# A change to a kernel

A Trainium2 kernel in raw Bass. Each change is traced through the code before it is run; then its result is given, and at the end why.

## The inputs

From the reference program:

~~~python
kernel_name = 'mk_macaron_d1_jaxref_r8_b0f5b7'
~~~

The reference program's inputs, by name, type and shape:

~~~text
L0_attn_x: float32 [16, 256, 128]
L0_attn_W_attn: float32 [128, 384]
L0_attn_b_attn: float32 [384]
L0_attn_W_proj: float32 [128, 128]
L0_attn_b_proj: float32 [128]
L0_ffn_Wg: float32 [16, 128]
L0_ffn_bg: float32 [16]
L0_ffn_Wgu: float32 [16, 128, 256]
L0_ffn_bgu: float32 [16, 256]
L0_ffn_Wd: float32 [16, 128, 128]
L0_ffn_bd: float32 [16, 128]
~~~

## The kernel

This version passes the check below. Parts that the changes do not touch are left out, as marked.

~~~python
from contextlib import ExitStack
import numpy as np
import concourse.bass as bass
from concourse import mybir
F32 = mybir.dt.float32
F32R = mybir.dt.float32r
BF16 = mybir.dt.bfloat16
I32 = mybir.dt.int32
U32 = mybir.dt.uint32
ALU = mybir.AluOpType
ACT = mybir.ActivationFunctionType
AX = mybir.AxisListType
P = 128
B, T, C = 16, 256, 128
N = B * T
NT = N // P
# ... lines 17 to 23 stand in the diff
QSIDE = NQ // SIDES
TSIDE = NT // SIDES
REGION = N // SIDES + P
TILES = TSIDE * TOPK + E
TABW = 2 * TILES
LAST = C - 1
UNROLL = 8
# ... lines 31 to 41 left out
GRP = 4
QT = T // P
HALF = P // 2
PARTS = HALF // D
QUARTER = P // 4
MAXP = 2
# ... lines 48 to 54 stand in the diff
K_Z, K_MQ, K_MK = 338, 466, 594
K_SEL = K_MK + 2 * P
K_EW = K_SEL + 2 * P
# ... lines 58 to 80 left out
class Chain:
# ... lines 82 to 87 left out
    def wait(self, value=None):
        self.eng.wait_ge(self.sem, self.count + self.turns if value is None else value)
# ... lines 90 to 96 left out
def build_block(nc, x, w_g, g_last, w_gu, up_last, w_d, b_d, attn_last, b_proj, w_attn, w_proj, konst, out):
    ctx = ExitStack()
    with ctx:
# ... lines 100 to 103 left out
        banks = ctx.enter_context(nc.psum_tensor("banks", [P, 8, 512], F32))
        bank = [banks[:, i, :] for i in range(8)]
# ... lines 106 to 138 left out
        mask = sb("mask", [P, NT, E], BF16)
# ... lines 140 to 186 left out
        maxima = sb("maxima", [P, 2, QT, P])
        maxima_b = maxima.rearrange("p s t w -> p (s t w)").bitcast(BF16).rearrange("p (s t w two) -> p s t w two", s=2, t=QT, two=2)[:, :, :, :, 1]
        by_rows = [m.rearrange("p s t (r w) -> p s t r w", r=2) for m in (maxima, maxima_b)]
        mT = sb("mT", [P, 2, QT * P], BF16)
        pT = sb("pT", [P, 2, 3 * GRP * P])
        w_tile = pT.rearrange("p a w -> p (a w)").rearrange("p (u w) -> p u w", u=UNROLL)
        ysum = sb("ysum", [P, QT * 2 * P])
        rsum = sb("rsum", [P, QT * H])
        yn = sb("yn", [P, QT * C])
        yT = sb("yT", [P, QT * P])
# ... lines 197 to 202 left out
        def merged(f, q):
            return f == 1 and q < MERGED
        def rows_of(f, q):
            at = NT * C + q * QUAD * C if f == 0 else SLOTS * QT * GRP * VW + 3 * GRP * P + q * QUAD * C
# ... lines 207 to 209 left out
        def before(q):
            return q + q // QSIDE
        def xnT_of(f, q):
            return xT.rearrange("p a c -> p (a c)") if merged(f, q) else xnT[:, q % 2, :]
# ... lines 214 to 234 stand in the diff
        s_wexp = sem("s_wexp")
        s_x = [sem(f"s_x{i}") for i in range(NQ)]
# ... lines 237 to 245 left out
        s_xnT = sem("s_xnT")
# ... lines 247 to 270 left out
        s_got = [sem(f"s_got{i}") for i in range(NQ)]
# ... lines 272 to 275 left out
        s_read = sem("s_read")
# ... lines 277 to 295 left out
        a_s_late = sem("a_s_late")
        a_s_low = sem("a_s_low")
        a_st_low = sem("a_st_low")
        a_max = sem("a_max")
        a_mTp = sem("a_mTp")
        a_mT = sem("a_mT")
        a_st = sem("a_st")
        a_exp = sem("a_exp")
        a_pv = sem("a_pv")
# ... lines 305 to 318 left out
        def stack_pair(sp, turn, half):
            x = turn * 2 + half
            first = isinstance(x, int)
            scored = None if first else sp.snap(x * 8 - 8)
            for which in range(2):
                sp.wait_ge(a_low[which], x + 1)
                if which == 0 and not first:
                    sp.wait_ge(a_st, scored)
# ... lines 327 to 344 left out
        def _(sp):
# ... lines 346 to 372 left out
            def load(p, t, k, rows):
                beyond_first(sp, s_xTp, p * PAIRS + (t * DUOS + (k + 1 - DUOS)))
                for i in range(2):
                    u = 2 * k + i
                    sp.dma_start(xt[:, u, :], rows_dram[bass.ds(rows[k % 2 * 2 + i], P), :]).then_inc(s_xt[u], 16)
            def load_turn(p, t):
                for k in range(DUOS):
                    if k % 2 == 0:
                        rows = registers(nc, sp, tab[0:1, p % SIDES, bass.ds(t * UNROLL + (TILES + 2 * k), 4)], SIDES * E * REGION)
# ... lines 382 to 390 left out
            for f in range(2):
                first, second = 2 * f, 2 * f + 1
# ... lines 393 to 412 left out
            sp.wait_ge(s_out, 16 * NQ)
        @block.gpsimd
        def _(pool):
# ... lines 416 to 419 left out
            nc.gpsimd.memset(xs[:, 0:QT, :], 0.0).then_inc(s_asetup, 1)
# ... lines 421 to 434 left out
            def gather_pair(x, those, paces):
                if x % QSIDE == 0 and those[0] == 0:
                    stored(x // QSIDE)
                if x > 0 and those[0] == 0:
                    pool.wait_ge(a_comb, x)
                gather(x, a_yg, a_got, those, paces)
# ... lines 441 to 453 left out
            def low_parts_in(n):
                return n + 3
# ... lines 456 to 467 left out
            def root(f, group, lo, hi):
                pool.wait_ge(s_veps, f * len(GROUPS) + group + 1)
                ts = slice(lo * QUAD, hi * QUAD)
                nc.gpsimd.tensor_tensor(rstd[:, ts], veps[:, ts], neghalf[:, ts], ALU.pow).then_inc(s_rstd, 1)
                if f == 1 and lo < MERGED:
                    pool.wait_ge(s_rstd, len(GROUPS) + group + 1)
                    nc.gpsimd.tensor_tensor(shift[:, ts], less[:, ts], rstd[:, ts], ALU.mult).then_inc(s_moved, 1)
            def scatter(f, those, paces=None):
                for j in those:
                    q, c = j // (QUAD * TOPK), j
                    if j % (QUAD * TOPK) == 0:
                        pool.wait_ge(s_pos, f * NQ + q + 1)
                    if paces is not None:
                        pool.wait_ge(*paces[j - those[0]])
                    pool.indirect_dma_start(
                        out=rows_dram, out_offset=bass.IndirectOffsetOnAxis(ap=posi[:, c:c + 1], axis=0),
                        in_=rows_of(f, q)[:, j // TOPK % QUAD, :], in_offset=None).then_inc(s_scat[q // QSIDE], 16)
            def of_quads(lo, hi):
                return range(lo * QUAD * TOPK, hi * QUAD * TOPK)
            for f in range(2):
                if f == 0:
                    for group, (lo, hi) in enumerate(GROUPS[:-1]):
                        root(0, group, lo, hi)
                    scatter(0, range(0, 3))
                    root(0, len(GROUPS) - 1, *GROUPS[-1])
                    by_router = [pace for q in range(1, NQ) for pace in [(s_logit, q + 1)] * 2 + [(s_rank, q + 1)] * 3]
                    by_pairs = [pace for k in range(1, PAIRS) for pace in [(s_xTp, k)] + [(s_y, k - 3)] * (k in (5, 9, 13, 17))]
                    scatter(0, range(3, 64), by_router + by_pairs[0:61 - len(by_router)])
# ... lines 496 to 503 left out
                    every = range(QUAD * TOPK)
                    of_first = [(s_y, PAIRS + 2 + j) for j in every]
                    of_second = [(s_y, PAIRS + 10 + j + j // 4 * 2) for j in every]
                    gather_pair(0, every, of_first)
                    combine(0)
                    gather_pair(1, every[0:4], of_second)
                    root_of_pair(0)
                    gather_pair(1, every[4:8], of_second)
# ... lines 512 to 521 stand in the diff
                            weigh(x + 1)
                        pool.wait_ge(a_max, low_parts_in(u))
# ... lines 524 to 553 stand in the diff
                            stored(SIDES + q // QSIDE)
                        paces = [(s_y, 3 * PAIRS + 4 + (q * QUAD * TOPK + j) * 2 // 3) for j in range(QUAD * TOPK)] if q < QSIDE else None
                        gather(q, last_results[:, q * QUAD * TOPK:(q + 1) * QUAD * TOPK, :], s_got[q], range(QUAD * TOPK), paces)
        def attention_scalar(act, normalise_rows, router):
            def evac_xT(x, at=7):
                act.wait_ge(a_Tp, x + 1)
                nc.scalar.activation(xaT[:, :], bank[at][:, :], ACT.Identity).then_inc(a_xT, 1)
            def high(which, x, at=7):
                act.wait_ge(a_made[which], x + 1)
                beyond_first(act, a_spread[which], x * 48)
                nc.scalar.activation(parts[which][:, 0, :], bank[at][:, :], ACT.Identity).then_inc(a_high[which], 1)
            def evac_v(x, half, at=7):
                act.wait_ge(a_v, x + 1)
                to = vz_pairs[:, half * 4 * QT * GRP:(half + 1) * 4 * QT * GRP, 0:3:2, 0:D]
                nc.scalar.activation(to, bank[at][:, :].rearrange("p (a j d) -> p a j d", j=2, d=D), ACT.Identity).then_inc(a_vs, 1)
            def evac_max(t, s):
                n = t * UNITS + s
                act.wait_ge(a_mTp, n + 1)
                beyond_first(act, a_st, n - 1)
                nc.scalar.activation(mT[:, s % 2, :], bank[0][:, 0:QT * P], ACT.Identity, scale=-1.0).then_inc(a_mT, 1)
            def exp(t, s):
                n = t * UNITS + s
                act.wait_ge(a_st, n + 1)
                nc.scalar.activation(pT[:, s % 2, :],
                                     banks[:, 3:6, :].rearrange("p a q -> p (a q)"), ACT.Exp, scale=SCALE).then_inc(a_exp, 1)
            def evac_sums(b):
                act.wait_ge(a_pv, (b + 1) * GRP)
                act.wait_ge(a_ytok, b + 1)
                nc.scalar.activation(ysum[:, :], bank[6][:, :], ACT.Identity).then_inc(a_ysum, 1)
            def evac_y_channels(b):
                act.wait_ge(a_ych, b + 2)
                nc.scalar.activation(yT[:, :], bank[7][:, 0:QT * P], ACT.Identity).then_inc(a_yT, 1)
            def first_pair(p, t, k):
# ... lines 587 to 599 left out
            def unit(t, s):
# ... lines 601 to 610 left out
                if steps.x is not None:
                    evac_xT(steps.x)
                if steps.project is not None:
                    evac_y_channels(steps.project)
                if steps.normalise is not None:
                    normalise(steps.normalise)
                normalise_rows(t, s)
                exp(t, s)
                if steps.sums is not None:
                    evac_sums(steps.sums)
                router(t, s)
            def normalise(x):
                act.wait_ge(a_moved, x - 1)
                act.wait_ge(a_Tp, x)
                for i in range(QUAD):
                    last = nc.scalar.activation(xa[:, i, 0:LAST], xr[:, x * QUAD + i, 0:LAST], ACT.Identity, bias=a_shift[:, i:i + 1], scale=a_rs[:, i:i + 1])
                last.then_inc(a_xn, 1)
            def units():
                evac_max(0, 0)
                attention_units(unit)
                evac_sums(B - 1)
                evac_y_channels(B - 1)
            return first_pair, units
        @block.scalar
        def _(act):
            act.dma_start(wg[:, :], w_g).then_inc(s_const, 16)
            act.dma_start(wg_last[:, :], g_last.partition_broadcast(P)).then_inc(s_const, 16)
            def evac_xn(f, q):
                act.wait_ge(s_xnTp, f * NQ + q + 1)
                if merged(f, q):
                    act.wait_ge(s_logit, f * NQ + q)
                elif q >= 2:
# ... lines 643 to 656 stand in the diff
                if f == 0:
                    first_pair, units = attention_scalar(act, normalise_rows, router)
                else:
                    units()
                def weigh_tokens():
                    act.wait_ge(s_mask, (f + 1) * NQ)
                    nc.scalar.activation(wts[:, 0, :], gap[:, :], ACT.Sigmoid).then_inc(s_wts, 1)
                    nc.scalar.activation(wts[:, 1, :], gap[:, :], ACT.Sigmoid, scale=-1.0).then_inc(s_wts, 1)
                def last_groups(p, t, k):
                    if p == SIDES:
                        at = t * DUOS + k
                        if at == 0:
                            evac_xn(1, MERGED)
                        if at == 4:
                            evac_xn(1, MERGED + 1)
                if f == 0:
                    for q in range(NQ):
# ... lines 674 to 689 left out
                def evac_x(p, t, k):
                    act.wait_ge(s_xTp, p * PAIRS + (t * DUOS + (k + 1)))
                    nc.scalar.activation(xT[:, k % 2, :], bank[k % 2][:, 0:2 * P], ACT.Identity).then_inc(s_xT, 1)
# ... lines 693 to 702 left out
        def attention_vector(dve, ch, router, in_tiles):
# ... lines 704 to 708 left out
            def stats(x):
                dve.wait_ge(a_comb, x + 1)
                ch.mark(nc.vector.memset(spare[:, :], 0.0))
                for i in range(QUAD):
                    ch.mark(nc.vector.bn_stats(a_st6[:, i, :], row(x, i)))
                settle()
                for i in range(QUAD):
                    ch.mark(nc.vector.bn_aggr(a_mv[:, i, :], a_st6[:, i, :]))
                ch.wait()
                nc.vector.tensor_scalar(a_less[:, :], a_mv[:, :, 0], -1.0, None, ALU.mult)
                nc.vector.tensor_scalar(a_ve[:, :], a_mv[:, :, 1], EPS, None, ALU.add).then_inc(a_veps, 1)
            def normalise(x):
                dve.wait_ge(a_rstd, x + 1)
                beyond_first(dve, a_Tp, x)
                if isinstance(x, int) and x == 0:
                    nc.vector.memset(xa[:, :, LAST:C], 1.0)
                for i in range(QUAD):
                    last = nc.vector.tensor_scalar(xa[:, i, 0:LAST], row(x, i)[:, 0:LAST], a_mv[:, i, 0:1], a_rs[:, i:i + 1], ALU.subtract, ALU.mult)
                last.then_inc(a_xn, 1)
            def split_rest(which, x, at=7):
                dve.wait_ge(a_high[which], x + 1)
                beyond_first(dve, a_low[which], x)
                nc.vector.tensor_tensor(rest[which][:, :], bank[at][:, :], parts[which][:, 0, :], ALU.subtract).then_inc(a_rest[which], 1)
# ... lines 732 to 736 left out
            def late_max(t, s):
                n = t * UNITS + s
                dve.wait_ge(a_s_late, n + 1)
# ... lines 740 to 742 left out
            def early_max(t, s):
# ... lines 744 to 747 left out
                dve.wait_ge(a_read, (n + 1) * QT * GRP)
                full, high = (of[:, n % 2, :, :, 0:2] for of in by_rows)
                nc.vector.tensor_tensor(by_rows[1][:, n % 2, :, :, 2:4], full, high, ALU.subtract).then_inc(a_max, 1)
# ... lines 751 to 757 left out
            def add_attention(b):
                dve.wait_ge(a_proj, b + 2)
                rows = xs[:, bass.ds((b + 1) * QT, QT), :].rearrange("p n c -> p (n c)")
                nc.vector.tensor_tensor(rows, bank[7][:, 0:QT * C], rows, ALU.add).then_inc(a_x2, 1)
# ... lines 762 to 768 left out
            def first_pair(p, t, k):
# ... lines 770 to 776 left out
                if (t, k) == (TURNS - 2, 1):
                    stats(0)
                if (t, k) == (TURNS - 2, 2):
                    normalise(0)
# ... lines 781 to 784 left out
                if (t, k) == (TURNS, 0):
                    stats(1)
                if (t, k) == (TURNS, 1):
                    normalise(1)
# ... lines 789 to 797 stand in the diff
                    split_rest(1, steps.k)
                if steps.divide is not None:
# ... lines 800 to 802 left out
                if steps.add is not None:
                    add_attention(steps.add)
                if steps.combine is not None:
                    stats(steps.combine)
                router(t, s, False)
            def units():
# ... lines 809 to 812 left out
                divide(B - 1)
                add_attention(B - 1)
            return first_pair, units
        @block.vector
        def _(dve):
# ... lines 818 to 825 left out
            for f in range(2):
                def stats(q):
                    if f == 0:
                        dve.wait_ge(s_x[q], 16)
                    else:
                        dve.wait_ge(a_x2, 2 * q + 3)
                    for t in range(QUAD * q, QUAD * q + QUAD):
                        ch.mark(nc.vector.bn_stats(st6[:, t, :], xr[:, t, :]))
                    ch.wait()
                    for t in range(QUAD * q, QUAD * q + QUAD):
                        ch.mark(nc.vector.bn_aggr(mv[:, t, :], st6[:, t, :]))
                def variances(q0, q1):
                    ch.wait()
                    ts = slice(QUAD * q0, QUAD * q1)
                    if f == 1:
                        nc.vector.tensor_scalar(less[:, ts], mv[:, ts, 0], -1.0, None, ALU.mult)
                    nc.vector.tensor_scalar(veps[:, ts], mv[:, ts, 1], EPS, None, ALU.add).then_inc(s_veps, 1)
                def normalise(q):
                    if f == 1 and q == NQ - 1:
                        nc.vector.memset(last_row[:, :, LAST:C], 1.0)
                    dve.wait_ge(s_rstd, len(GROUPS) + group_of(q) + 1 if f == 1 else root_of(q) + 1)
                    for t in range(QUAD * q, QUAD * q + QUAD):
                        last = nc.vector.tensor_scalar(rows_of(f, q)[:, t - QUAD * q, 0:LAST], xr[:, t, 0:LAST], mv[:, t, 0:1], rstd[:, t:t + 1],
                                                       ALU.subtract, ALU.mult)
                    last.then_inc(s_xn, 1)
                reads = {}
                def read(q, what, ins):
                    if merged(f, q):
                        ins.then_inc(s_read, 1)
# ... lines 855 to 857 left out
                def after_read(q, what):
                    if merged(f, q):
                        dve.wait_ge(s_read, reads[what, q])
                    else:
                        ch.wait()
# ... lines 863 to 869 stand in the diff
                        ch.mark(nc.vector.max(mx[:, QUAD * q + i, :], lg[:, q, i, :]))
                    ch.wait()
# ... lines 872 to 877 stand in the diff
                    ch.mark(nc.vector.tensor_tensor(
                        oh[:, ts, :, :].rearrange("p n k e -> p (n k) e"),
                        kc[:, K_E:K_E + E].unsqueeze(1).to_broadcast([P, QUAD * TOPK, E]),
                        mif[:, ts, :].rearrange("p n k -> p (n k)").unsqueeze(2).to_broadcast([P, QUAD * TOPK, E]), ALU.is_equal))
                    ch.wait()
                    ch.mark(nc.vector.tensor_tensor(mask[:, ts, :], oh[:, ts, 0, :], oh[:, ts, 1, :], ALU.add))
                    ch.wait()
# ... lines 885 to 890 stand in the diff
                                                             kc[:, K_BASE + q // QSIDE * E:K_BASE + (q // QSIDE + 1) * E].unsqueeze(1).to_broadcast([P, QUAD, E]), ALU.add))
                def positions(q):
                    after_read(q, "ranks")
                    for k in range(TOPK):
                        ch.mark(nc.vector.tensor_tensor(
                            rsel[:, q, :, :].rearrange("p (n k) e -> p n k e", k=TOPK)[:, :, k, :],
                            oh[:, QUAD * q:QUAD * q + QUAD, k, :], rank[:, q, :, :], ALU.mult))
                    ch.wait()
                    cs = slice(QUAD * TOPK * q, QUAD * TOPK * (q + 1))
                    ch.mark(nc.vector.tensor_reduce(posf[:, cs], rsel[:, q, :, :], AX.X, ALU.add))
                    ch.wait()
                    nc.vector.tensor_copy(posi[:, cs], posf[:, cs]).then_inc(s_pos, 1)
                def split_biases():
# ... lines 904 to 908 left out
                    ch.mark(nc.vector.tensor_copy(bias_mid[:, :], bias_in[:, :]))
                    ch.wait()
# ... lines 911 to 942 stand in the diff
                        reads[what, p] = len(reads) + 1
                    else:
                        ch.mark(ins)
                def after_counted(p, what):
                    if p == SIDES:
                        dve.wait_ge(s_read, reads[what, p])
                    else:
                        ch.wait()
                def table_counts(p):
                    base = K_BASE + p % SIDES * E
                    dve.wait_ge(s_count, p + 1)
                    counted(p, "tokens", nc.vector.tensor_tensor(delta[:, p % SIDES, :], counts_bank(p)[:, P:P + E], kc[:, base:base + E], ALU.add))
                    counted(p, "counts", nc.vector.tensor_scalar(cnt[:, :], counts_bank(p)[0:E, 0:P], 1.0 / P, (P - 1.0) / P - 0.5 + 0.5 / P, ALU.mult, ALU.add))
                    after_counted(p, "counts")
                    ch.mark(nc.vector.tensor_scalar(cntr[:, :], cnt[:, :], ROUND, None, ALU.add))
                    ch.wait()
                    nc.vector.tensor_scalar(ntile[:, :], cntr[:, :], -ROUND, None, ALU.add).then_inc(s_ntile, 1)
                def table_rest(p):
                    dve.wait_ge(s_cum, p + 1)
                    counted(p, "sums", nc.vector.tensor_copy(cum[:, :], cum_bank(p)))
                    after_counted(p, "sums")
                    ch.mark(nc.vector.scalar_tensor_tensor(out=delta[:, p % SIDES, :], in0=cum[:, 0:E], scalar=float(P),
                                                           in1=delta[:, p % SIDES, :], op0=ALU.mult, op1=ALU.subtract))
                    ch.mark(nc.vector.tensor_scalar(below[:, :], cum[:, :], kc[:, K_ROW:K_ROW + 1], None, ALU.is_le))
                    ch.wait()
                    ch.mark(nc.vector.tensor_tensor(hot[:, :], below[:, E:2 * E], below[:, 0:E], ALU.subtract))
                    ch.mark(nc.vector.tensor_scalar(rowof[:, :], delta[:, p % SIDES, :], -1.0, kc[:, K_ROW128:K_ROW128 + 1], ALU.mult, ALU.add))
                    ch.wait()
                    ch.mark(nc.vector.tensor_tensor(tmp2[:, 0, :], hot[:, :], kc[:, K_EW:K_EW + E], ALU.mult))
                    ch.mark(nc.vector.tensor_tensor(tmp2[:, 1, :], hot[:, :], rowof[:, :], ALU.mult))
                    ch.wait()
                    ch.mark(nc.vector.tensor_reduce(tabf[:, :], tmp2[:, :, :], AX.X, ALU.add))
                    ch.wait()
                    beyond_first(dve, s_tab, 32 * p)
                    nc.vector.tensor_copy(tabc[:, :], tabf[:, :]).then_inc(s_table, 1)
# ... lines 978 to 998 left out
                if f == 0:
                    first_pair, units = attention_vector(dve, ch, router, in_tiles)
# ... lines 1001 to 1060 left out
                def last_groups(p, t, k):
# ... lines 1062 to 1064 left out
                    if at == 1:
                        read_logits(MERGED)
                        top2(MERGED)
                    if at == 2:
                        normalise(MERGED + 1)
                    if at == 4:
                        read_ranks(MERGED)
                        positions(MERGED)
                    if at == 6:
                        read_logits(MERGED + 1)
                        top2(MERGED + 1)
                    if at == 8:
                        read_ranks(MERGED + 1)
                        positions(MERGED + 1)
                    if at == 9:
                        table_counts(3)
                    if at == 11:
                        table_rest(3)
# ... lines 1083 to 1086 left out
                expert_passes(dve, f, (2, gate), (4, evac_y), chain=(ch, 2), hook=first_pair if f == 0 else last_groups)
# ... lines 1088 to 1090 left out
                for q in range(NQ):
                    dve.wait_ge(s_got[q], 16 * QUAD * TOPK)
                    for k in range(TOPK):
                        for t in range(q * QUAD, (q + 1) * QUAD):
                            ins = nc.vector.scalar_tensor_tensor(out=xr[:, t, :], in0=last_results[:, t * TOPK + k, :],
                                                                 scalar=wts[:, k, t:t + 1], in1=xr[:, t, :], op0=ALU.mult, op1=ALU.add)
                            if k < TOPK - 1:
                                ch.mark(ins)
# ... lines 1099 to 1105 stand in the diff
                    last = nc.tensor.transpose(bank[at][:, i * P:(i + 1) * P], xa[:, i, :], ident)
                last.then_inc(a_Tp, 1)
            def project(which, x, at=7):
                if which == 0:
                    pe.wait_ge(a_xT, x + 1)
                nc.tensor.matmul(bank[at][:, :], w_in[:, which * C:(which + 1) * C], xaT[:, :], start=True, stop=True).then_inc(a_made[which], 1)
            def values(x, at=7):
                for i in range(QUAD):
                    for h in range(2):
                        last = nc.tensor.matmul(bank[at][h * HALF:(h + 1) * HALF, i * C:(i + 1) * C], xaT[:, i * P + h * HALF:i * P + (h + 1) * HALF],
                                                w_in[:, 2 * C:3 * C], start=i == 0, stop=i == QUAD - 1)
                last.then_inc(a_v, 1)
            def slot_of(s, g):
                return s % GRP ^ g % 2
            def head(s, g):
                v, j = s // GRP, slot_of(s, g)
                r = j % 2 * HALF
                return slice(r, r + HALF), v // 2, 2 * g + j // 2, v % 2 * T
            def late_scores(t, s):
                n, v, j = t * UNITS + s, s // GRP, s % GRP
                if j == 0 and v % 2 == 0:
                    pe.wait_ge(a_stack[v // 2], (t + 1) * 32)
                beyond_first(pe, a_read, n * QT * GRP - GRP)
                q, k = stack
                for g in (1, 0, 3, 2):
                    r, pair, m, o = head(s, g)
                    c = g // 2 * T
                    last = nc.tensor.matmul(bank[1 + g % 2][:, c:c + T], q[r, pair, m, o + P:o + T], k[r, pair, m, o:o + T],
                                            start=g // 2 == 0, stop=g // 2 == 1)
                last.then_inc(a_s_late, 1)
# ... lines 1136 to 1148 left out
            def max_T(t, s):
                n = t * UNITS + s
                pe.wait_ge(a_max, n + 1)
                for qt in range(QT):
                    last = nc.tensor.matmul(bank[0][:, qt * P:(qt + 1) * P], maxima_b[:, s % 2, qt, :], identb[:, :], start=True, stop=True)
                last.then_inc(a_mTp, 1)
            def weights(t, s, ahead):
# ... lines 1156 to 1158 left out
                pe.wait_ge(a_mT, n + 1)
# ... lines 1160 to 1169 left out
                def first_keys(g):
                    r, pair, m, o = head(s, g)
                    c = g // 2 * T
                    nc.tensor.matmul(bank[3 + g % 2][:, c:c + T], k[r, pair, m, o:o + P], q[r, pair, m, o:o + T], start=False, stop=False)
                def last_keys(g):
                    r, pair, m, o = head(s, g)
                    nc.tensor.matmul(bank[5][:, g * P:(g + 1) * P], k[r, pair, m, o + P:o + T], q[r, pair, m, o + P:o + T],
                                     start=False, stop=False)
                def first_mask(a, half):
                    r = maxima(a)
                    to = bank[3 + a].rearrange("p (g h k) -> p g h k", g=2, h=QT * 2)[:, :, half, :]
                    nc.tensor.matmul(to, mask_k[r, half, :], identb[r, r].unsqueeze(1).to_broadcast([HALF, 2, HALF]), start=False, stop=half == 1)
                def last_mask(a, half):
                    r = maxima(a)
                    to = bank[5].rearrange("p (g a h k) -> p g a h k", g=2, a=2, h=2)[:, :, a, half, :]
# ... lines 1185 to 1199 left out
                less_first(2)
                pe.wait_ge(a_st_low, n + 1)
                less_last(1)
# ... lines 1203 to 1208 stand in the diff
                last_keys(3)
                first_keys(0)
                last_mask(1, 0)
# ... lines 1212 to 1218 left out
                last_mask(1, 1).then_inc(a_st, 1)
            def weigh_values(t, s):
                n, v, j = t * UNITS + s, s // GRP, s % GRP
# ... lines 1222 to 1226 left out
                for kt in range(QT):
                    for g in range(GRP):
                        slot = slot_of(s, g)
                        at = slot // 2 * 6 * D + slot % 2 * 2 * D
                        of_head = vz[:, (v * QT + kt) * GRP + g, at:at + QUARTER]
                        c = slot // 2 * T
                        c0 = (g % 2 * 2 + g // 2) * T
                        w = pT[:, s % 2, c0:c0 + T] if kt == 0 else pT[:, s % 2, GRP * T + g * P:GRP * T + (g + 1) * P]
                        last = nc.tensor.matmul(bank[6][g * QUARTER:(g + 1) * QUARTER, c + kt * P:c + T], of_head, w,
                                                start=j == 0 and kt == 0, stop=j == GRP - 1 and kt == 1)
                last.then_inc(a_pv, 1)
            def tokens_first(b):
                pe.wait_ge(a_ysum, b + 2)
                for qt in range(QT):
# ... lines 1241 to 1248 left out
            def project_out(b):
                pe.wait_ge(a_yT, b + 2)
                nc.tensor.matmul(bank[7][:, 0:QT * C].rearrange("p (n c) -> p n c", c=C), ones[0:3, :],
                                 bias3[0:3, :].unsqueeze(1).to_broadcast([3, QT, C]), start=True, stop=False)
                for i in range(QT):
                    for h in range(2):
                        last = nc.tensor.matmul(bank[7][h * HALF:(h + 1) * HALF, i * C:(i + 1) * C], yT[:, i * P + h * HALF:i * P + (h + 1) * HALF],
                                                w_out[:, :], start=False, stop=i == QT - 1)
                last.then_inc(a_proj, 1)
            def first_pair(p, t, k):
# ... lines 1259 to 1276 left out
            def bank7_read(t, s):
                steps = Steps(t, s)
                for step, sem_read in ((steps.q, a_rest[0]), (steps.k, a_rest[1]), (steps.v, a_vs), (steps.x, a_xT)):
                    if step is not None:
                        pe.wait_ge(sem_read, step + 1)
                if steps.divide is not None:
                    pe.wait_ge(a_yn, steps.divide + 2)
# ... lines 1284 to 1294 stand in the diff
                t0, s0 = t, s
                t, s = t + s // UNITS, s % UNITS
                n = t * UNITS + s
                steps = Steps(t, s)
                if steps.scores_next:
# ... lines 1300 to 1305 stand in the diff
                    project(0, steps.q)
                if steps.k is not None:
                    project(1, steps.k)
                if steps.v is not None:
                    values(steps.v)
                if steps.x is not None:
                    rows_T(steps.x)
                if steps.divide is not None:
                    tokens_first(steps.divide)
                if steps.project is not None:
                    channels_first(steps.project)
                weights(t, s, after(t, s, 2) if steps.scores_next else None)
                if s0 > 0:
# ... lines 1319 to 1327 stand in the diff
                late_scores(0, 1)
                max_T(0, 0)
# ... lines 1330 to 1334 left out
                weigh_values(TURNS_A - 1, UNITS - 1)
                bank7_free(TURNS_A - 1, UNITS - 1)
                tokens_first(B - 1)
                channels_first(B - 1)
                project_out(B - 1)
            return first_pair, units
        @block.tensor
        def _(pe):
            pe.wait_ge(s_const, 48)
            pe.wait_ge(s_setup, 2)
            for f in range(2):
                def transposes(q):
                    pe.wait_ge(s_xn, f * NQ + q + 1)
                    if q >= 2:
                        pe.wait_ge(s_xnT, f * NQ + q - 1)
# ... lines 1350 to 1353 left out
                def logits(q):
                    pe.wait_ge(s_xnT, f * NQ + q + 1)
                    if q >= 2:
                        pe.wait_ge(s_mask, f * NQ + q - 1)
                    for i in range(QUAD):
                        last = nc.tensor.matmul(logits_bank(f, q)[:, i * E:(i + 1) * E], xnT_of(f, q)[:, i * P:(i + 1) * P], wg[:, :],
                                                start=True, stop=True)
                    last.then_inc(s_logit, 1)
                def ranks(q):
                    pe.wait_ge(s_mask, f * NQ + q + 1)
                    if q >= 2:
                        pe.wait_ge(s_pos, f * NQ + q - 1)
                    o = ranks_bank(f, q)
                    nc.tensor.matmul(o, tri[:, :], mask[:, QUAD * q:QUAD * q + QUAD, :].rearrange("p n e -> p (n e)"), start=True, stop=False)
                    for i in range(QUAD - 1):
                        n = QUAD - 1 - i
                        nc.tensor.matmul(o[:, (i + 1) * E:].rearrange("p (n e) -> p n e", n=n), ones[:, :],
# ... lines 1371 to 1386 stand in the diff
                def sums(p):
# ... lines 1388 to 1394 stand in the diff
                    counts(p)
                    sums(p)
                    pe.wait_ge(s_table, p + 1)
                if f == 0:
                    for q in range(NQ + 1):
                        if q < NQ:
                            transposes(q)
                            logits(q)
                        if q != 1:
                            ranks(max(q - 1, 0))
# ... lines 1405 to 1407 left out
                def last_groups(p, t, k):
# ... lines 1409 to 1411 left out
                    if at == 0:
                        transposes(MERGED)
                        logits(MERGED)
                    if at == 3:
                        ranks(MERGED)
                    if at == 4:
                        transposes(MERGED + 1)
                    if at == 5:
                        logits(MERGED + 1)
                    if at == 7:
                        ranks(MERGED + 1)
# ... lines 1423 to 1492 left out
    return next(group for group, (lo, hi) in enumerate(GROUPS) if lo <= q < hi)
def group_of(q):
    return next(group for group, (lo, hi) in enumerate(GROUPS_2) if lo <= q < hi)
# ... lines 1496 to 1503 left out
        for behind, step in steps:
# ... lines 1505 to 1568 left out
~~~

## The check

Each version is built for the chip and then run in the instruction-level simulator with its race detector on. The run must end, and the outputs must be finite and agree with the reference within bounds. A version can fail by a data race, a semaphore race, a deadlock, NaN or inf, wrong values, a read of memory that it has not written, or a refusal by the build. The simulator fills memory that was never written with NaN and refuses most reads of bytes that still belong to an earlier tile.

## Change 1, to the kernel above

~~~diff
--- before.py
+++ after.py
@@ -17,7 +17,7 @@
 QUAD = 4
 NQ = NT // QUAD
 GROUPS = ((0, 1), (1, 2), (2, 4), (4, 8))
-GROUPS_2 = ((0, 2), (2, 4), (4, 5), (5, 6), (6, 7), (7, 8))
+GROUPS_2 = tuple((q, q + 1) for q in range(NQ))
 MERGED = NQ - 2
 E, TOPK, F = 16, 2, 128
 SIDES = 2
@@ -48,7 +48,17 @@
 SLOTS = 4
 UNITS = SLOTS * GRP
 TURNS_A = B // SLOTS
-ROUTED_FROM = TURNS_A * UNITS - 20
+ROUTED = {
+    "stats": (12, 20, 28, 36, 44, 52),
+    "rows": (14, 22, 30, 38, 46, 54),
+    "logits": (15, 23, 31, 39, 47, 55),
+    "best": (21, 29, 37, 45, 50, 56),
+    "mask": (23, 31, 39, 47, 51, 57),
+    "ranks": (24, 32, 40, 48, 52, 58),
+    "positions": (25, 33, 41, 49, 53, 59),
+}
+TABLE_COUNTS, TABLE_SUMS = 53, 56
+LAST_STATS, LAST_ROWS = 60, 62
 K_ID, K_TRI = 0, 128
 K_E, K_BASE, K_ROW, K_ROW128 = 256, 272, 304, 305
 K_U = 306
@@ -214,21 +224,21 @@
         def turn_bank(f, q):
             return bank[7] if merged(f, q) else bank[4 + q % 2] if f == 1 else bank[q % 2]
         def logits_bank(f, q):
+            if merged(f, q):
+                return bank[0][:, QT * P:QT * P + QUAD * E]
             return turn_bank(f, q)[:, 0:QUAD * E] if f == 1 else bank[2 + q % 2][:, 0:QUAD * E]
         def ranks_bank(f, q):
+            if merged(f, q):
+                return bank[0][:, QT * P + QUAD * E:QT * P + 2 * QUAD * E]
             return turn_bank(f, q)[:, QUAD * E:2 * QUAD * E] if f == 1 else bank[4 + q % 2][:, 0:QUAD * E]
         def counts_bank(p):
-            return (bank[6], bank[6], bank[7][:, P:], bank[4][:, P:])[p]
+            return (bank[6], bank[6], bank[0][:, QT * P:], bank[4][:, P:])[p]
         def cum_bank(p):
             return bank[7][:, 0:2 * E] if p < SIDES else counts_bank(p)[:, P + E:P + 3 * E]
-        def router_step(n, first):
-            q, odd = divmod(n - ROUTED_FROM - first, 2)
-            return q if not odd and 0 <= q < MERGED else None
-        def first_table(n, step):
-            return n == ROUTED_FROM + (13, 15)[step]
+        def routed(n, step):
+            return ROUTED[step].index(n) if n in ROUTED[step] else None
         def reads_until(n):
-            return sum(ROUTED_FROM + 2 * q + first <= n for q in range(MERGED) for first in (3, 5)) + \
-                2 * (n >= ROUTED_FROM + 13) + (n >= ROUTED_FROM + 15)
+            return sum(at <= n for step in ("logits", "ranks") for at in ROUTED[step]) + 2 * (n >= TABLE_COUNTS) + (n >= TABLE_SUMS)
         last_results = by_token.rearrange("p (n c) -> p n c", c=C)
         s_const = sem("s_const")
         s_masks = sem("s_masks")
@@ -512,10 +522,11 @@
                     combine(1)
                     root_of_pair(1)
                     gather_pair(2, every, [(s_y, 2 * PAIRS)] * len(every))
+                    def in_units(*units):
+                        return [(a_max, min(low_parts_in(n), B * GRP)) for n in units]
                     for x in range(1, B // 2):
                         later, latest = x + 1 < B // 2, x + 2 < B // 2
                         u = UNITS // 2 * (x - 1)
-                        of_units = [(a_max, low_parts_in(u + n)) for n in (2, 2, 3, 4, 5, 5, 6, 6)]
                         if later:
                             if x > 1:
                                 pool.wait_ge(a_max, low_parts_in(u - 1))
@@ -524,30 +535,40 @@
                         parts_of(0, x)
                         if later:
                             add_result(x + 1, 0)
+                        else:
+                            scatter(1, range(12, 13))
                         pool.wait_ge(a_max, low_parts_in(u + 1))
                         parts_of(1, x)
                         if later:
                             add_result(x + 1, 1)
+                        else:
+                            scatter(1, range(13, 14))
+                        of_units = in_units(*(u + n for n in (2, 2, 3, 4, 5, 5, 6, 6)))
                         if latest:
                             gather_pair(x + 2, every[0:3], of_units)
+                        elif later:
+                            scatter(1, range(0, 3), in_units(u + 2, u + 2, u + 3))
                         if later:
                             root_of_pair(x + 1)
                         if latest:
-                            gather_pair(x + 2, every[3:8], of_units)
-                        if x == 6:
-                            root(1, 0, *GROUPS_2[0])
-                            root(1, 1, *GROUPS_2[1])
-                    every_unit = B * GRP
-                    by_step = [pace for u in range(every_unit - 13, every_unit - 1)
-                               for pace in ((a_s_late, min(u + 3, every_unit)), (a_mTp, min(u + 2, every_unit)), (a_st, u + 1), (a_pv, u))]
-                    root(1, 2, *GROUPS_2[2])
-                    scatter(1, of_quads(0, 2), by_step[0:16])
-                    root(1, 3, *GROUPS_2[3])
-                    scatter(1, of_quads(2, 5), by_step[16:40])
-                    root(1, 4, *GROUPS_2[4])
-                    scatter(1, of_quads(5, 6), by_step[40:48])
+                            gather_pair(x + 2, every[3:4], of_units)
+                            if x > 1:
+                                root(1, x - 2, *GROUPS_2[x - 2])
+                            gather_pair(x + 2, every[4:8], of_units)
+                        elif later:
+                            scatter(1, range(3, 4), in_units(u + 4))
+                            root(1, x - 2, *GROUPS_2[x - 2])
+                            scatter(1, range(4, 12), in_units(u + 4, u + 5, u + 5, u + 6, u + 6, u + 6, u + 7, u + 7))
+                        else:
+                            scatter(1, range(14, 19), in_units(u + 2, u + 2, u + 3, u + 3, u + 4))
+                            root(1, x - 2, *GROUPS_2[x - 2])
+                            scatter(1, range(19, 26), in_units(u + 5, u + 5, u + 6, u + 6, u + 6, u + 7, u + 7))
+                            u += UNITS // 2
+                            scatter(1, range(26, 37), in_units(u, u, u, u + 1, u + 1, u + 2, u + 2, u + 2, u + 3, u + 3, u + 4))
+                            root(1, MERGED, *GROUPS_2[MERGED])
+                            scatter(1, range(37, 48), in_units(u + 5, u + 5) + [(a_pv, u + n) for n in (5, 5, 6, 6, 6, 7, 7, 7, 8)])
                 else:
-                    root(1, 5, *GROUPS_2[5])
+                    root(1, NQ - 1, *GROUPS_2[NQ - 1])
                     scatter(1, of_quads(6, 8))
                     for q in range(NQ):
                         if q % QSIDE == 0:
@@ -643,14 +664,14 @@
                     act.wait_ge(s_logit, f * NQ + q - 1)
                 nc.scalar.activation(xnT_of(f, q), turn_bank(f, q), ACT.Identity).then_inc(s_xnT, 1)
             def normalise_rows(t, s):
-                q = router_step(t * UNITS + s, 2)
+                q = routed(t * UNITS + s, "rows")
                 if q is not None:
                     act.wait_ge(s_moved, group_of(q) + 1)
                     for t in range(QUAD * q, QUAD * q + QUAD):
                         last = nc.scalar.activation(rows_of(1, q)[:, t - QUAD * q, 0:LAST], xr[:, t, 0:LAST], ACT.Identity, bias=shift[:, t:t + 1], scale=rstd[:, t:t + 1])
                     last.then_inc(s_xn, 1)
             def router(t, s):
-                q = router_step(t * UNITS + s, 2)
+                q = routed(t * UNITS + s, "rows")
                 if q is not None:
                     evac_xn(1, q)
             for f in range(2):
@@ -789,9 +810,9 @@
             def unit(t, s):
                 t, s = t + s // UNITS, s % UNITS
                 steps = Steps(t, s)
-                router(t, s, True)
                 if steps.scores_next:
                     late_max(*after(t, s, 2))
+                router(t, s, True)
                 if steps.q is not None:
                     split_rest(0, steps.q)
                 if steps.k is not None:
@@ -863,7 +884,7 @@
                 def read_logits(q):
                     dve.wait_ge(s_logit, f * NQ + q + 1)
                     read(q, "logits", nc.vector.tensor_copy(lg[:, q, :, :], logits_bank(f, q).rearrange("p (n e) -> p n e", n=QUAD)))
-                def top2(q):
+                def best(q):
                     ts = slice(QUAD * q, QUAD * q + QUAD)
                     after_read(q, "logits")
                     for i in range(QUAD):
@@ -872,6 +893,8 @@
                     for i in range(QUAD):
                         ch.mark(nc.vector.max_index(mi[:, QUAD * q + i, :], mx[:, QUAD * q + i, :], lg[:, q, i, :]))
                     ch.mark(nc.vector.tensor_tensor(gap[:, ts], mx[:, ts, 0], mx[:, ts, 1], ALU.subtract))
+                def choose(q):
+                    ts = slice(QUAD * q, QUAD * q + QUAD)
                     ch.wait()
                     ch.mark(nc.vector.tensor_copy(mif[:, ts, :], mi[:, ts, 0:TOPK]))
                     ch.wait()
@@ -885,6 +908,9 @@
                     ch.mark(nc.vector.tensor_reduce(msum[:, q, :], mask[:, ts, :].rearrange("p n e -> p e n"), AX.X, ALU.add))
                     ch.wait()
                     nc.vector.tensor_tensor(macc[:, before(q) + 1, :], macc[:, before(q), :], msum[:, q, :], ALU.add).then_inc(s_mask, 1)
+                def top2(q):
+                    best(q)
+                    choose(q)
                 def read_ranks(q):
                     dve.wait_ge(s_rank, f * NQ + q + 1)
                     read(q, "ranks", nc.vector.tensor_tensor(rank[:, q, :, :], ranks_bank(f, q).rearrange("p (n e) -> p n e", n=QUAD),
@@ -911,32 +937,32 @@
                     ch.mark(nc.vector.tensor_tensor(bias_in[:, :], bias_in[:, :], bias_mid[:, :], ALU.subtract))
                     ch.wait()
                     nc.vector.tensor_copy(bias_lo[:, :], bias_in[:, :]).then_inc(s_setup, 1)
-                def router(t, s, before):
+                def router(t, s, reading):
                     n = t * UNITS + s
-                    even = n if s % GRP == 0 else n - 1 if s % GRP == 3 else -1
-                    if before:
-                        if s % 2 == 1 and router_step(even, 4) is not None:
-                            top2(router_step(even, 4))
-                        for group, first in enumerate((1, 3, 5, 9, 16)):
-                            if n == ROUTED_FROM + first:
-                                for q in range(*GROUPS_2[group]):
-                                    stats(q)
-                                variances(*GROUPS_2[group])
-                        if n == ROUTED_FROM + 18:
-                            normalise(MERGED)
+                    if reading:
+                        if routed(n, "logits") is not None:
+                            read_logits(routed(n, "logits"))
+                        if routed(n, "ranks") is not None:
+                            read_ranks(routed(n, "ranks"))
+                        if n == TABLE_COUNTS:
+                            table_counts(2)
+                        if n == TABLE_SUMS:
+                            table_rest(2)
                         return
-                    if s % 2 == 0 and router_step(even, 4) is not None:
-                        top2(router_step(even, 4))
-                    if router_step(n, 5) is not None:
-                        read_ranks(router_step(n, 5))
-                    if router_step(n, 3) is not None:
-                        read_logits(router_step(n, 3))
-                    if router_step(even, 6) is not None:
-                        positions(router_step(even, 6))
-                    if first_table(n, 0):
-                        table_counts(2)
-                    if first_table(n, 1):
-                        table_rest(2)
+                    if routed(n, "stats") is not None:
+                        stats(routed(n, "stats"))
+                        variances(*GROUPS_2[routed(n, "stats")])
+                    if routed(n, "best") is not None:
+                        best(routed(n, "best"))
+                    if routed(n, "mask") is not None:
+                        choose(routed(n, "mask"))
+                    if routed(n, "positions") is not None:
+                        positions(routed(n, "positions"))
+                    if n == LAST_STATS:
+                        stats(MERGED)
+                        variances(*GROUPS_2[MERGED])
+                    if n == LAST_ROWS:
+                        normalise(MERGED)
                 def counted(p, what, ins):
                     if p == SIDES:
                         ins.then_inc(s_read, 1)
@@ -1099,7 +1125,7 @@
                         if k < TOPK - 1:
                             ch.wait()
                     ins.then_inc(s_comb, 1)
-        def attention_tensor(pe, router):
+        def attention_tensor(pe, small_products, turn_rows):
             def rows_T(x, at=7):
                 pe.wait_ge(a_xn, x + 1)
                 for i in range(QUAD):
@@ -1203,6 +1229,8 @@
                 less_last(3)
                 if ahead:
                     pe.wait_ge(a_mT, n + 2)
+                    if reads_until(n) > reads_until(n - 1):
+                        pe.wait_ge(s_read, reads_until(n))
                     early(0)
                     early(2).then_inc(a_s_low, 1)
                 last_keys(1)
@@ -1284,11 +1312,9 @@
                 if steps.project is not None:
                     pe.wait_ge(a_x2, steps.project + 2)
             def bank7_free(t, s):
-                n = t * UNITS + s
-                if router_step(n, 2) is not None:
-                    pe.wait_ge(s_xnT, NQ + router_step(n, 2) + 1)
-                elif router_step(n, 3) is not None or router_step(n, 5) is not None:
-                    pe.wait_ge(s_read, reads_until(n))
+                q = routed(t * UNITS + s, "rows")
+                if q is not None:
+                    pe.wait_ge(s_xnT, NQ + q + 1)
                 else:
                     bank7_read(t, s)
             def unit(t, s):
@@ -1300,6 +1326,7 @@
                     late_scores(*after(t, s, 2))
                 if steps.max_next:
                     max_T(*after(t, s, 1))
+                small_products(n)
                 if s0 > 0:
                     bank7_free(*after(t0, s0 - 1, 0))
                 if steps.q is not None:
@@ -1319,9 +1346,9 @@
                     weigh_values(*after(t0, s0 - 1, 0))
                 if steps.project is not None:
                     project_out(steps.project)
-                if any(router_step(n, first) is not None for first in (2, 3, 5)):
+                if routed(n, "rows") is not None:
                     bank7_read(t, s)
-                    router(n)
+                    turn_rows(routed(n, "rows"))
             def units():
                 late_scores(0, 0)
                 early_scores(0, 0)
@@ -1371,16 +1398,15 @@
                                          mask[:, QUAD * q + i, :].unsqueeze(1).to_broadcast([P, n, E]), start=False, stop=False)
                     nc.tensor.matmul(o.rearrange("p (n e) -> p n e", n=QUAD), ones[:, :],
                                      macc[:, before(q), :].unsqueeze(1).to_broadcast([P, QUAD, E]), start=False, stop=True).then_inc(s_rank, 1)
-                def router(n):
-                    for first, do in ((2, transposes), (3, logits)):
-                        if router_step(n, first) is not None:
-                            do(router_step(n, first))
-                    if first_table(n, 0):
+                def small_products(n):
+                    if routed(n, "logits") is not None:
+                        logits(routed(n, "logits"))
+                    if routed(n, "ranks") is not None:
+                        ranks(routed(n, "ranks"))
+                    if n == TABLE_COUNTS:
                         counts(2)
-                    if first_table(n, 1):
+                    if n == TABLE_SUMS:
                         sums(2)
-                    if router_step(n, 5) is not None:
-                        ranks(router_step(n, 5))
                 def counts(p):
                     nc.tensor.matmul(counts_bank(p)[0:E, 0:P], macc[:, before(QSIDE * (p % SIDES + 1) - 1) + 1, :], ones[:, :], start=True, stop=True)
                     nc.tensor.matmul(counts_bank(p)[:, P:P + E], ones[:, :], macc[:, before(QSIDE * (p % SIDES + 1) - 1) + 1, :], start=True, stop=True).then_inc(s_count, 1)
@@ -1388,7 +1414,7 @@
                     pe.wait_ge(s_ntile, p + 1)
                     nc.tensor.matmul(cum_bank(p), ntile[:, :], utri[:, :], start=True, stop=True).then_inc(s_cum, 1)
                 if f == 0:
-                    first_pair, units = attention_tensor(pe, router)
+                    first_pair, units = attention_tensor(pe, small_products, transposes)
                 else:
                     units()
                 def table(p):
~~~

### Trace

1. Hunks in order.
- `GROUPS_2` becomes eight single quads; `s_veps`, `s_rstd`, `s_moved` counts change.
- `ROUTED`, `TABLE_COUNTS=53`, `TABLE_SUMS=56`, `LAST_STATS=60`, `LAST_ROWS=62` replace `ROUTED_FROM`.
- Merged logits move to `bank[0]` columns 256:320, merged ranks to 320:384, `counts_bank(2)` to `bank[0][:, 256:]` (counts 256:384, tokens 384:400, cum 400:432). `reads_until` is recounted.
- Pool: `in_units` paces on `a_max`; `root(1, ..)` and `scatter(1, 0..47)` move into the `x` loop; the last root is index 7.
- Scalar: `normalise_rows` and `evac_xn` at "rows" units.
- Vector: `router(t, s, True)` moves after `late_max`; `top2` splits into `best` and `choose`; the router is rescheduled.
- Tensor: `small_products(n)` follows `max_T`; a new `s_read` wait in `weights`; `bank7_free` loses its `s_read` wait; `turn_rows` at "rows" units.

2. Constants. NT=32, NQ=8, MERGED=6, UNITS=16, TURNS_A=4, so units run 0..63 and B*GRP=64. QT*P=256 and QUAD*E=64. Column 432 is inside the 512 of a bank. `len(GROUPS)=4`, so `root(1, g)` waits `s_veps >= 5+g` and `normalise_rows` waits `s_moved >= q+1`. Variances come at 12, 20, ..., 52, 60 for groups 0..6, in order; group 7's lines are left out. `normalise(MERGED)` waits `s_rstd >= 4+6+1 = 11`, the count after `root(1, 6)`. The counts agree.

3. Tensor write to bank 0 against the scalar read. The Trainium skill, PSUM, states that two engines in one bank and quadrant collide even on disjoint columns. In unit n the tensor queue runs `max_T(n+1)` into columns 0:256, with `then_inc(a_mTp, 1)` giving n+2, then at once `small_products(n)`. The scalar `evac_max(n+1)` waits `a_mTp >= n+2`, reads `bank[0][:, 0:QT * P]` and increments `a_mT`. Does `logits` wait for that read? Its printed waits are `s_xnT >= NQ+q+1` and `s_mask >= NQ+q-1`; `ranks` waits `s_mask` and `s_pos`; `counts` waits nothing; `sums` waits `s_ntile`. None names `a_mT`.

4. Numbers for step 3, first trip. Unit 15, q=0: `max_T(16)` makes `a_mTp` 17. `logits(0)` waits `s_xnT >= 9`, which the scalar engine gives in unit 14 at `router`, after `exp(14)`. `evac_max(16)` cannot precede that point: it needs `max_T(16)`, issued in tensor unit 15 after `turn_rows(0)` at the end of unit 14, and its call sits in the left-out head of the scalar unit (lines 601 to 610). If `evac_max(16)` were queued before `evac_xn(1, 0)`, the wait on `s_xnT` would cover it; the tensor order allows that, since `max_T(16)` comes before the `s_xnT` wait. The call site is not printed.

5. Locating the call from printed lines. `units()` runs `evac_max(0, 0)` before unit 0, and tensor `max_T(0, 0)` likewise, while tensor unit n runs `max_T(n+1)`. The `ahead` branch of `weights(n)` waits `a_mT >= n+2`, which is `evac_max(n+1)`, before `a_st` reaches n+1, and `exp(n)` waits `a_st >= n+1`. So `evac_max(n+1)` stands before `exp(n)`. It also needs `max_T(n+1)`, issued after `weights(n-1)`; `exp(n-1)` is followed by `router(n-1)` in the same unit. In the printed body nothing lies between `exp`, `evac_sums` and `router`, so `evac_max(16)` comes in scalar unit 15, after `evac_xn(1, 0)` of unit 14. The open case of step 4 is closed: `s_xnT` does not cover it.

6. Consequence. `evac_max(16)` reads bank 0 columns 0:256 after `a_mTp >= 17`; `logits(0)` writes columns 256:320 of all 128 partitions after `s_xnT >= 9`. No semaphore links the two in either direction. The vector `read_logits(0)` waits `s_logit >= 9` only and reads bank 0 columns 256:320, also unordered with the scalar read. The first wait on `a_mT >= 17` comes later, in `weights(15)`. The same holds at unit 24 (`ranks(0)`, `s_mask >= 9` given in vector unit 23), at 53 (`counts(2)`) and at 58. The tail of lines 1300 to 1304 shows no added wait, and `max_T` ends at its increment. These are same-bank, same-quadrant accesses on disjoint columns with nothing ordering them.

7. The new `s_read` wait. `reads_until(15)=1`, (23)=2, (24)=3. Vector read order: logits 15, 23, ranks 24, ..., ranks 52, two counts at 53, logits 55, sums 56, ranks 58: total 12+3=15, monotone by unit. The wait sits beside `a_mT >= n+2` before `early(0)`, which points to `early` writing bank 0 (lines 1136 to 1148 and the `early` body are left out). It orders vector reads before later tensor writes, including `max_T(n+2)`. It does nothing for step 6. All read units are at most 58, and `ahead` looks two units forward.

8. Column reuse inside bank 0. `ranks(4)` at 52 fills 320:384, read under `reads_until(52)`; `counts(2)` at 53 overwrites 256:400 after that wait. `logits(5)` at 55 follows the count reads of 53. `counts(2)` reads `macc[:, 4]`, from `choose(3)` at 47, covered by the `s_mask >= 13` wait of `ranks(4)`. `ranks` keeps its `start=True` group contiguous on the queue, so no foreign start clears its bits.

9. Shared `xT` for merged quads. `evac_xn(1, q)` waits `s_logit >= NQ+q`, the logits of q-1 seven units earlier. `bank7_free` waits `s_xnT` before bank 7 is reused; bank 7 no longer holds logits, so the dropped `s_read` wait costs nothing.

10. Deadlock check. `logits(2)` at 31 needs `choose(0)` at 23; `logits(5)` at 55 needs `choose(3)` at 47; `ranks(5)` at 58 needs `choose(5)` at 57 and `positions(3)` at 49. `stats(0)` at 12 waits `a_x2 >= 3`; the schedule of `add_attention` is in `Steps`, left out. Pool `root(1, 0)` at x=2, u=8 follows a pace of `a_max >= 15`, before rows at 14. At x=6, u=40, scatters 8..11 need `positions(1)` at 33. At x=7, u=48, scatters 24, 25 need `positions(3)` at 49; 32..39 need 53; 40..47 need 59 with paces up to `a_pv >= 64`. `root(1, 6)` needs stats at 60 and precedes them; `normalise(6)` at 62 gets it. No cycle shows.

11. Split of `top2`. `choose` opens with `ch.wait()`, covering `best`; `after_read` uses `reads["logits", q]`, recorded earlier in program order.

12. Weighing. Counts, column reuse and waits close. The open fault is bank 0: from unit 15, the tensor write of `logits(0)` and the vector `read_logits(0)` have no order with the scalar `evac_max(16)` in the same bank. The columns are disjoint, so a purely byte-level detector would let it pass, and unseen lines leave some doubt. The forecast is a data race through a PSUM bank conflict on bank 0, first at unit 15.

Verdict before the run: it fails with a data race (chance of passing: 30 in 100).

### Result

The version failed with a data race.

~~~text
PsumBankConflict: PSUM bank conflict (core 0): PE WRITE(banks) and the earlier Activation READ(banks) both use PSUM bank 0, partitions 0-31, and nothing orders them: the earlier instruction is Activation instruction #316 and engine PE is only synchronized with Activation instructions through #315.
Prior Instruction I-3431 : ACT Activation wait:S[a_st]>=15 out=[dt.bfloat16@mT_set:[[512, 128], [1, 256]]] in=[dt.float32@banks_set:[[4096, 128], [1, 256]], 0, -1, 0] func=ActivationFunctionType.Identity  update:S[a_mT]++1
Current Instruction I-10519 :  PE Matmult wait:S[s_xnT]>=9 out=[dt.float32@banks_set+256:[[4096, 128], [1, 16]]] in=[dt.float32@wg_set:[[16, 128], [1, 16]], dt.float32@xT_set:[[512, 128], [1, 128]]] start_tensor_calc=True stop_tensor_calc=True tile_size=(128, 128) tile_position=(0, 0) 
~~~

## Trying a fix

Steps 3 to 6 found this: PE I-10519 is `logits(0)` (`s_xnT>=9`, bank 0 offset 256), against `evac_max(16)`, Activation #316. One repair is to wait for `a_mT >= n + 2` first. `weights` already waits that before `early`, so `small_products(n)` belongs there, covering all four products and vector reads.

~~~diff
--- before.py
+++ after.py
@@ -1230,4 +1230,5 @@
                 if ahead:
                     pe.wait_ge(a_mT, n + 2)
+                    small_products(n)
                     if reads_until(n) > reads_until(n - 1):
                         pe.wait_ge(s_read, reads_until(n))
@@ -1327,5 +1328,4 @@
                 if steps.max_next:
                     max_T(*after(t, s, 1))
-                small_products(n)
                 if s0 > 0:
                     bank7_free(*after(t0, s0 - 1, 0))
~~~

Each small product now follows the scalar read of bank 0, and the vector read follows it through `s_logit`, `s_rank`, `s_count` or `s_cum`. The `s_read` wait still guards `early`. All product units are at most 58, likely within the `ahead` branch. The vector read now waits for the middle of `weights`; a left-out wait there could close a cycle, or the first race may have hidden another. Neither shows in the printed lines. Chance of passing: 77 in 100.

The patched version passed the check.

The run confirms that the new place orders the products and closes no deadlock; the version was not run on a chip. The patch cures the fault for logits, ranks, counts and sums, and orders the vector reads too, though neither part was tested alone. It gives up issuing the products right after `max_T`, ahead of the projections and the first part of `weights`. That all product units reach the `ahead` branch rested on left-out lines.

## Why change 1 failed

The rule is that of the Trainium skill, "PSUM — Partial Sum Buffer": accesses by two engines must be ordered per bank and quadrant, even on disjoint columns. Before the change the merged logits, ranks and counts lay in `bank[7]`, away from the bank that `evac_max` reads.

A chip would be harmed when the accesses overlap: the same page reports status 1004 and wrong read data.

The trace in hindsight. Steps 3, 5 and 6 decided it, and they hold. Step 4's "cannot precede that point" does not follow from the reason it gives, since the tensor order alone allows either place, as the same step then says. Step 5 supplied the place by inference from printed lines; the message's #315 and #316 bear out its place after `evac_xn(1, 0)`. Step 7 guessed that `early` writes bank 0, and step 10's `a_max >= 15` assumed the indexing of the unprinted `gather`; neither is settled directly. Step 12's doubt about a byte-level detector is settled: the check works per bank and quadrant. The second pair of step 6, `read_logits(0)` against the scalar read, is ordered in the patched version through `s_logit`, because `logits(0)` itself now follows the `a_mT` wait.

To carry over. When a change puts a small result into spare columns of a PSUM bank already in use, list every engine that touches that bank in the same quadrants, and find an order through semaphores for each pair of accesses by different engines that could otherwise overlap, reads against reads included; disjoint columns do not separate them.
